# A change to a kernel

A Trainium2 kernel in Tile. Each change is traced through the code before it is run; then its result is given, and at the end why.

## The inputs

From the reference program:

~~~python
kernel_name = 'mk_conv_preact_d2_conv_nhwc192_2ff76a'
~~~

The reference program's inputs, by name, type and shape:

~~~text
x: float32 [4, 64, 64, 192]
L0_conv_in_proj_weight: float32 [768, 192]
L0_conv_out_proj_weight: float32 [192, 384]
L0_conv_x_proj_weight: float32 [4, 44, 384]
L0_conv_dt_projs_weight: float32 [4, 384, 12]
L0_conv_dt_projs_bias: float32 [4, 384]
L0_conv_A_logs: float32 [1536, 16]
L0_conv_Ds: float32 [1536]
L0_conv_out_norm_weight: float32 [384]
L0_conv_out_norm_bias: float32 [384]
L1_conv_W_in: float32 [192, 768]
L1_conv_conv_w: float32 [384, 1, 3, 3]
L1_conv_conv_b: float32 [384]
L1_conv_W_x: float32 [384, 44]
L1_conv_W_dt: float32 [12, 384]
L1_conv_b_dt: float32 [384]
L1_conv_A_log: float32 [384, 16]
L1_conv_D_param: float32 [384]
L1_conv_W_out: float32 [384, 192]
L1_conv_gamma: float32 [384]
L1_conv_beta: float32 [384]
~~~

## The kernel

This version passes the check below. Parts that the changes do not touch are left out, as marked.

~~~python
import math
from contextlib import ExitStack
import numpy as np
import concourse.bass as bass
import concourse.tile as tile
from concourse import mybir
from concourse._compat import with_exitstack
F32 = mybir.dt.float32
AF = mybir.ActivationFunctionType
ALU = mybir.AluOpType
NB, HW, CH = 4, 64, 192
L = HW * HW
DI, NS, DR, KD = 384, 16, 12, 4
ND = DI // 128
CB, NC2 = 96, 2
LC = 512
NCH = L // LC
NG = 2
NXD = DR + 2 * NS
NX = 64
NJ = LC // 128
LN_1E12 = math.log(1e12)
GN_EPS = 1e-5
ALL_ZERO = -105.0
def bc(ap, axis, n):
    ap = ap.unsqueeze(axis)
    shape = list(ap.shape)
    shape[axis] = n
    return ap.to_broadcast(shape)
class Layer:
    def __init__(self, tc, ctx, consts, second, w, scratch, alive=None):
        nc = tc.nc
        self.tc, self.second, self.w = tc, second, w
        self.alive = alive
        self.ident, self.group, self.onesm, self.one = consts
        self.xg_dram, self.bc_pool = scratch
        self.n_xp = 1 if second else KD
        wp = ctx.enter_context(tc.tile_pool(name=f"w{second:d}", bufs=1))
        def load(name, shape):
            t = wp.tile(shape, F32, name=f"{name}_{second:d}")
            nc.sync.dma_start(t, w[name])
            return t
        self.w_xp = load("w_xp", [128, ND, self.n_xp, NXD])
        self.w_dt = load("w_dt", [DR, self.n_xp, DI])
        self.b_dt = load("b_dt", [128, self.n_xp, ND])
        self.gamma = load("gamma", [128, ND])
        self.beta = load("beta", [128, ND])
        self.A = load("A_log", [128, self.n_xp, ND, NS])
        nc.scalar.activation(self.A, self.A, AF.Exp)
        nc.vector.tensor_scalar_mul(self.A, self.A, -1.0)
        if alive is not None:
            self.A_max = wp.tile([128, ND], F32, name="A_max")
            nc.vector.tensor_reduce(self.A_max, self.A[:, 0], mybir.AxisListType.X, ALU.max)
        d = load("D", [128, self.n_xp, ND])
        self.dsum = wp.tile([128, ND], F32, name=f"dsum_{second:d}")
        if second:
            self.cw = load("conv_w", [128, ND, 9])
            self.cb = load("conv_b", [128, ND])
            nc.vector.tensor_scalar_mul(self.dsum, d[:, 0, :], float(KD))
        else:
            nc.vector.tensor_add(self.dsum, d[:, 0, :], d[:, 1, :])
            nc.vector.tensor_add(self.dsum, self.dsum, d[:, 2, :])
            nc.vector.tensor_add(self.dsum, self.dsum, d[:, 3, :])
        self.ln_eps = wp.tile([128, 1], F32, name=f"ln_eps_{second:d}")
        nc.vector.memset(self.ln_eps, 1e-5 if second else 1e-6)
        self.gn_eps = wp.tile([128, 1], F32, name=f"gn_eps_{second:d}")
        nc.vector.memset(self.gn_eps, GN_EPS)
        self.ln_q = wp.tile([128, 1], F32, name=f"ln_q_{second:d}")
        nc.vector.memset(self.ln_q, LN_1E12)
    def run(self, src, dst):
        tc = self.tc
        with tc.tile_pool(name="u", bufs=1) as pu:
            self.u = pu.tile([128, ND, L], F32, name="u")
            self.project(src)
            with tc.tile_pool(name="y", bufs=1) as py:
                self.y = py.tile([128, ND, L], F32, name="y")
                self.scans()
                self.finish(src, dst)
    def project(self, src):
        nc, tc, second = self.tc.nc, self.tc, self.second
        with ExitStack() as ctx:
            pool = lambda name, bufs, **k: ctx.enter_context(tc.tile_pool(name=name, bufs=bufs, **k))
# ... lines 83 to 85 left out
            w_in = ps.tile([CB, NC2, 2 * DI], F32, name="w_in")
            nc.sync.dma_start(w_in, self.w["w_in"])
            xT = px.tile([CB, NC2, L], F32, name="xT")
            stats = ps.tile([CB, NC2, NCH, nc.vector.BN_STATS_DIM], F32, name="stats")
            for t in range(NCH):
                xl = pl.tile([128, LC // 128, CH], F32, name="xl")
                nc.sync.dma_start(xl, src[t * LC : (t + 1) * LC, :].rearrange("(j p) c -> p j c", p=128))
                for i in range(NC2):
                    tp = pt.tile([CB, LC], F32, name="tp")
# ... lines 95 to 98 left out
            mv = ps.tile([CB, NC2, 2], F32, name="mv")
            for i in range(NC2):
                nc.vector.bn_aggr(mv[:, i, :], stats[:, i].rearrange("p t s -> p (t s)"))
            g1 = pt.tile([CB, 2 * NC2], F32, name="g1", tag="tp")
            nc.tensor.matmul(g1, self.group, mv.rearrange("p i s -> p (i s)"), start=True, stop=True)
            gs = ps.tile([CB, NC2, 2], F32, name="gs")
            nc.vector.tensor_copy(gs.rearrange("p i s -> p (i s)"), g1)
            dm = ps.tile([CB, NC2], F32, name="dm")
            nc.vector.tensor_sub(dm, mv[:, :, 0], gs[:, :, 0])
            nc.vector.tensor_mul(dm, dm, dm)
            g2 = pt.tile([CB, NC2], F32, name="g2", tag="tp")
            nc.tensor.matmul(g2, self.group, dm, start=True, stop=True)
            rs = ps.tile([CB, NC2], F32, name="rs")
# ... lines 112 to 118 left out
            def in_proj(e, t):
                pp = pm.tile([128, LC], F32, name="pp")
                for i in range(NC2):
                    nc.tensor.matmul(
                        pp,
                        w_in[:, i, e * 128 : (e + 1) * 128],
                        xT[:, i, t * LC : (t + 1) * LC],
                        start=(i == 0),
                        stop=(i == NC2 - 1),
                    )
                return pp
            if second:
                pd, pc = pool("dg", 2), pool("pad", 2)
                rows = LC // HW
                for e in range(ND):
                    dg = pd.tile([128, 9, 128], F32, name="dg")
                    for tap in range(9):
                        nc.vector.tensor_scalar_mul(dg[:, tap, :], self.ident, self.cw[:, e, tap : tap + 1])
                    pad = pc.tile([128, HW + 2, HW + 2], F32, name="pad")
# ... lines 138 to 143 left out
                    for t in range(NCH):
                        cp = pm.tile([128, LC], F32, name="pp")
# ... lines 146 to 159 left out
            for t in range(NCH):
                zg = pl.tile([128, ND, LC], F32, name="zg", bufs=2)
# ... lines 162 to 164 left out
    def scans(self):
        nc, tc, second = self.tc.nc, self.tc, self.second
        with ExitStack() as ctx:
            pool = lambda name, bufs, **k: ctx.enter_context(tc.tile_pool(name=name, bufs=bufs, **k))
# ... lines 169 to 172 left out
            def view(t, k, c):
                if k % 2 == 0:
                    return t[..., c * LC : (c + 1) * LC].rearrange("... (a b) -> ... a b", b=HW)
                n = LC // HW
                order = "p d (h w) -> p d w h" if len(t.shape) == 3 else "p (h w) -> p w h"
                v = t.rearrange(order, w=HW)
                return v[:, :, c * n : (c + 1) * n, :] if len(t.shape) == 3 else v[:, c * n : (c + 1) * n, :]
            def fold(ap):
                return ap.rearrange("... (a b) -> ... a b", b=HW)
            def along(ap, k):
                return ap if k < 2 else ap[:, ::-1]
            def last(ap, k):
                return ap[..., LC - 1 : LC] if k < 2 else ap[..., 0:1]
            cum_before = {}
# ... lines 187 to 190 left out
            def prepare(k, c, first):
                ws = 0 if second else k
                xp = ps_x.tile([NXD, LC], F32, name="xp")
                for d in range(ND):
                    nc.tensor.matmul(
                        xp, self.w_xp[:, d, ws, :], view(self.u[:, d, :], k, c), start=(d == 0), stop=(d == ND - 1)
                    )
                xd = pv.tile([NXD, LC], F32, name="xd")
                nc.scalar.copy(xd, xp)
                rows = self.bc_pool.tile([2 * NS, LC], F32, name="rows")
                nc.sync.dma_start(rows, xd[DR:NXD, :])
                dt = pv.tile([128, ND, LC], F32, name="dt")
                e = pv.tile([128, ND, LC], F32, name="dtu")
                w = pv.tile([128, ND, LC], F32, name="cum", bufs=2 if second else 1)
                for d in range(ND):
                    dp = ps_d.tile([128, LC], F32, name="dp")
                    nc.tensor.matmul(
                        dp, self.w_dt[:, ws, d * 128 : (d + 1) * 128], xd[0:DR, :], start=True, stop=True
                    )
                    bias = self.b_dt[:, ws, d : d + 1]
                    nc.scalar.activation(dt[:, d, :], dp, AF.Relu, bias=bias)
                    nc.scalar.activation(e[:, d, :], dp, AF.Abs, bias=bias)
                nc.scalar.activation(e, e, AF.Exp, scale=-1.0)
                nc.scalar.activation(w, e, AF.Identity, bias=self.one)
                nc.vector.scalar_tensor_tensor(e, w, 1.0, e, ALU.subtract, ALU.subtract)
                nc.scalar.activation(w, w, AF.Ln)
                nc.vector.tensor_sub(w, w, e)
                nc.vector.tensor_add(dt, dt, w)
                dtu = e
                for d in range(ND):
                    nc.vector.tensor_mul(fold(dtu[:, d, :]), fold(dt[:, d, :]), view(self.u[:, d, :], k, c))
                if second:
                    cum = w
                    for d in range(ND):
                        nc.vector.tensor_tensor_scan(
                            along(cum[:, d, :], k),
                            self.one.to_broadcast([128, LC]),
                            along(dt[:, d, :], k),
                            0.0 if first else last(cum_before["cum"][:, d, :], k),
                            ALU.mult,
                            ALU.add,
                        )
                    cum_before["cum"] = cum
                    if short:
                        end = pv.tile([128, ND, 1], F32, name="end")
                        nc.vector.tensor_mul(end, last(cum, k), self.A_max.unsqueeze(2))
                        top = pv.tile([128, 1], F32, name="top")
                        nc.vector.tensor_reduce(
                            top, end.rearrange("p d o -> p (d o)"), mybir.AxisListType.X, ALU.max
                        )
                        nc.vector.tensor_max(self.alive, self.alive, top)
                return dt, dtu, w, rows
# ... lines 243 to 248 left out
            for at, (k, c, first) in enumerate(items):
                ws = 0 if second else k
                dt, dtu, cum, rows = ready
                yp = [ps_y.tile([128, LC], F32, name="yp") for _ in range(ND)]
                for g in range(NS // NG):
                    bct = pb.tile([128, NG, 2, LC], F32, name="bct")
# ... lines 255 to 258 left out
                    a = pw.tile([128, NG, ND, LC], F32, name="a")
                    x = pw.tile([128, NG, ND, LC], F32, name="x")
# ... lines 261 to 291 left out
                    carry[g] = pk.tile([128, NG, ND], F32, name=f"carry{g}")
# ... lines 293 to 313 left out
    def finish(self, src, dst):
        nc, tc = self.tc.nc, self.tc
        with ExitStack() as ctx:
            pool = lambda name, bufs, **k: ctx.enter_context(tc.tile_pool(name=name, bufs=bufs, **k))
            pl, pw = pool("fl", 2), pool("fw", 2)
            pm = pool("fm", 4, space=bass.MemoryType.PSUM)
            po = pool("fo", 4, space=bass.MemoryType.PSUM)
            nj = LC // 128
            w_out = ctx.enter_context(tc.tile_pool(name="fc", bufs=1)).tile([128, ND, CH], F32, name="w_out")
            nc.sync.dma_start(w_out, self.w["w_out"])
            for t in range(NCH):
                pos = lambda a: a[t * LC : (t + 1) * LC, :].rearrange("(j p) c -> p j c", p=128)
                zg = pl.tile([128, ND, LC], F32, name="zg")
                nc.sync.dma_start(zg, self.xg_dram[t])
                xl = pl.tile([128, nj, CH], F32, name="xl")
                nc.sync.dma_start(xl, pos(src))
                yt = self.y[:, :, t * LC : (t + 1) * LC]
                mean = pm.tile([128, LC], F32, name="mean", tag="m")
                for d in range(ND):
                    nc.tensor.matmul(mean, self.onesm, yt[:, d, :], start=(d == 0), stop=(d == ND - 1))
                dif = pw.tile([128, ND, LC], F32, name="dif")
                nc.vector.tensor_sub(dif, yt, bc(mean, 1, ND))
                sq = pw.tile([128, ND, LC], F32, name="sq")
                nc.scalar.activation(sq, dif, AF.Square)
                var = pm.tile([128, LC], F32, name="var", tag="m")
                for d in range(ND):
                    nc.tensor.matmul(var, self.onesm, sq[:, d, :], start=(d == 0), stop=(d == ND - 1))
                rs = pw.tile([128, LC], F32, name="rs")
                nc.scalar.activation(rs, var, AF.Sqrt, bias=self.ln_eps)
                nc.vector.reciprocal(rs, rs)
                nc.vector.tensor_mul(dif, dif, bc(rs, 1, ND))
                for d in range(ND):
                    nc.vector.tensor_scalar(
                        dif[:, d, :], dif[:, d, :], self.gamma[:, d : d + 1], self.beta[:, d : d + 1], ALU.mult, ALU.add
                    )
                nc.vector.tensor_mul(dif, dif, zg)
                ot = pw.tile([128, nj, CH], F32, name="ot")
                for j in range(nj):
                    op = po.tile([128, CH], F32, name="op")
                    for d in range(ND):
                        nc.tensor.matmul(
                            op,
                            dif[:, d, j * 128 : (j + 1) * 128],
                            w_out[:, d, :],
                            start=(d == 0),
                            stop=(d == ND - 1),
                        )
                    nc.vector.tensor_add(ot[:, j, :], op, xl[:, j, :])
                nc.sync.dma_start(pos(dst), ot)
class FirstLayer:
    def __init__(self, tc, ctx, consts, w, gate, bc_pool, dram):
        nc = tc.nc
        self.tc, self.w = tc, w
        self.ident, self.group, self.one = consts
        self.gate, self.bc_pool = gate, bc_pool
        self.uT_dram, self.y_dram = dram
        wp = ctx.enter_context(tc.tile_pool(name="wf", bufs=1))
        def load(name, shape):
            t = wp.tile(shape, F32, name=f"{name}_f")
            nc.sync.dma_start(t, w[name])
            return t
        self.w_xp = load("w_xq", [128, ND, KD, NX])
        self.w_dt = load("w_dtb", [DR + 1, KD, DI])
        self.gamma = load("gamma", [128, ND])
        self.beta = load("beta", [128, ND])
        self.A = load("A_log", [128, KD, ND, NS])
        nc.scalar.activation(self.A, self.A, AF.Exp)
        nc.vector.tensor_scalar_mul(self.A, self.A, -1.0)
        self.xbias = load("x_bias", [NX, 1])
        self.ln_eps = wp.tile([128, 1], F32, name="ln_eps_f")
        nc.vector.memset(self.ln_eps, 1e-6)
        self.gn_eps = wp.tile([128, 1], F32, name="gn_eps_f")
        nc.vector.memset(self.gn_eps, GN_EPS)
    def run(self, src, dst):
        with self.tc.tile_pool(name="u", bufs=1) as pu:
            self.u = pu.tile([128, ND, L], F32, name="u")
            self.project(src)
            self.scans()
        self.finish(src, dst)
    def project(self, src):
        nc, tc = self.tc.nc, self.tc
        with ExitStack() as ctx:
            pool = lambda name, bufs, **k: ctx.enter_context(tc.tile_pool(name=name, bufs=bufs, **k))
            px, pl, ps = pool("xT", 1), pool("ld", 3), pool("st", 1)
            pm = pool("pm", 4, space=bass.MemoryType.PSUM)
            pt = pool("pt", 2, space=bass.MemoryType.PSUM)
            pq = pool("pq", 2, space=bass.MemoryType.PSUM)
            w_in = ps.tile([CB, NC2, 2 * DI], F32, name="w_in")
            nc.sync.dma_start(w_in, self.w["w_in"])
            d4 = ps.tile([128, KD, DI], F32, name="d4")
            nc.sync.dma_start(d4, self.w["D_rows"].partition_broadcast(128))
            dsum = ps.tile([128, DI], F32, name="dsum")
# ... lines 406 to 408 left out
            xT = px.tile([CB, NC2, L], F32, name="xT")
            stats = ps.tile([CB, NC2, NCH, nc.vector.BN_STATS_DIM], F32, name="stats")
            for t in range(NCH):
                xl = pl.tile([128, LC // 128, CH], F32, name="xl")
                nc.sync.dma_start(xl, src[t * LC : (t + 1) * LC, :].rearrange("(j p) c -> p j c", p=128))
                for i in range(NC2):
                    tp = pt.tile([CB, LC], F32, name="tp")
                    for j in range(LC // 128):
                        nc.tensor.transpose(tp[:, j * 128 : (j + 1) * 128], xl[:, j, i * CB : (i + 1) * CB], self.ident)
                    nc.scalar.copy(xT[:, i, t * LC : (t + 1) * LC], tp)
                    nc.vector.bn_stats(stats[:, i, t, :], tp)
            mv = ps.tile([CB, NC2, 2], F32, name="mv")
            for i in range(NC2):
                nc.vector.bn_aggr(mv[:, i, :], stats[:, i].rearrange("p t s -> p (t s)"))
            g1 = pt.tile([CB, 2 * NC2], F32, name="g1", tag="tp")
            nc.tensor.matmul(g1, self.group, mv.rearrange("p i s -> p (i s)"), start=True, stop=True)
            gs = ps.tile([CB, NC2, 2], F32, name="gs")
            nc.vector.tensor_copy(gs.rearrange("p i s -> p (i s)"), g1)
            dm = ps.tile([CB, NC2], F32, name="dm")
            nc.vector.tensor_sub(dm, mv[:, :, 0], gs[:, :, 0])
            nc.vector.tensor_mul(dm, dm, dm)
            g2 = pt.tile([CB, NC2], F32, name="g2", tag="tp")
            nc.tensor.matmul(g2, self.group, dm, start=True, stop=True)
            rs = ps.tile([CB, NC2], F32, name="rs")
            nc.vector.tensor_add(rs, gs[:, :, 1], g2)
            nc.scalar.activation(rs, rs, AF.Sqrt, bias=self.gn_eps[:CB])
            nc.vector.reciprocal(rs, rs)
            for t in range(NCH):
                for i in range(NC2):
                    part = xT[:, i, t * LC : (t + 1) * LC]
                    nc.vector.tensor_scalar(part, part, gs[:, i, 0:1], rs[:, i : i + 1], ALU.subtract, ALU.mult)
            def in_proj(e, t):
                pp = pm.tile([128, LC], F32, name="pp")
                for i in range(NC2):
                    nc.tensor.matmul(
                        pp,
                        w_in[:, i, e * 128 : (e + 1) * 128],
                        xT[:, i, t * LC : (t + 1) * LC],
                        start=(i == 0),
                        stop=(i == NC2 - 1),
                    )
                return pp
            for t in range(NCH):
                for e in range(ND):
                    nc.scalar.copy(self.u[:, e, t * LC : (t + 1) * LC], in_proj(e, t))
                ut = pl.tile([128, NJ, DI], F32, name="ut", bufs=2)
                du = pl.tile([128, NJ, DI], F32, name="du", bufs=2)
                for j in range(NJ):
                    q = pq.tile([128, DI], F32, name="q")
                    for e in range(ND):
                        at = t * LC + j * 128
                        nc.tensor.transpose(q[:, e * 128 : (e + 1) * 128], self.u[:, e, at : at + 128], self.ident)
                    nc.scalar.copy(ut[:, j, :], q)
                    nc.vector.tensor_mul(du[:, j, :], q, dsum)
                rows = lambda a: a[t * LC : (t + 1) * LC, :].rearrange("(j p) e -> p j e", p=128)
                nc.sync.dma_start(rows(self.uT_dram), ut)
                nc.sync.dma_start(rows(self.y_dram), du)
            for t in range(NCH):
                zg = pl.tile([128, ND, LC], F32, name="zg", bufs=2)
# ... lines 468 to 470 left out
    def scans(self):
        nc, tc = self.tc.nc, self.tc
        with ExitStack() as ctx:
            pool = lambda name, bufs, **k: ctx.enter_context(tc.tile_pool(name=name, bufs=bufs, **k))
            p1, p2, p3, p4 = pool("b1", 1), pool("b2", 2), pool("b3", 3), pool("b4", 4)
            pk = pool("ca", 2)
            ps_y = pool("psy", 1, space=bass.MemoryType.PSUM)
            ps_x = pool("psx", 3, space=bass.MemoryType.PSUM)
            ps_m = pool("psm", 2, space=bass.MemoryType.PSUM)
            ident = self.ident
            n8 = LC // HW
            def view(t, k, c):
                if k % 2 == 0:
                    return t[:, c * LC : (c + 1) * LC].rearrange("p (a b) -> p a b", b=HW)
                return t.rearrange("p (h w) -> p w h", w=HW)[:, c * n8 : (c + 1) * n8, :]
            def along(ap, k):
                return ap if k < 2 else ap[:, ::-1]
            def last(ap, k):
                return ap[..., LC - 1 : LC] if k < 2 else ap[..., 0:1]
            def rows(tile_, dram, k, c):
                if k % 2 == 0:
                    return [(tile_, dram[c * LC : (c + 1) * LC, :].rearrange("(j p) e -> p j e", p=128))]
                v = dram.rearrange("(h w) e -> w h e", w=HW)[c * n8 : (c + 1) * n8]
                v = v.rearrange("(j s) h e -> s h j e", s=2)
                return [(tile_[s * HW : (s + 1) * HW], v[s]) for s in range(2)]
            def load(name, dram, k, c):
                t = p1.tile([128, NJ, DI], F32, name=name)
                for to, of in rows(t, dram, k, c):
                    nc.sync.dma_start(to, of)
                return t
            class Item:
                def __init__(self, k, c):
                    self.k, self.c = k, c
                    self.yold = None
                    self.first = c == (0 if k < 2 else NCH - 1)
                def project(self, d):
                    if d == 0:
                        self.xp = ps_m.tile([NX, LC], F32, name="xp", tag="m")
                    u = view(self_u[:, d, :], self.k, self.c)
                    nc.tensor.matmul(self.xp, w_xp[:, d, self.k, :], u, start=(d == 0), stop=(d == ND - 1))
                def rows_out(self):
                    self.xd = p2.tile([NX, LC], F32, name="xd")
                    nc.vector.tensor_scalar(self.xd, self.xp, xbias, None, ALU.add)
                    self.rows = bc_pool.tile([NS, LC], F32, name="rows")
                    nc.sync.dma_start(self.rows, self.xd[48:64, :])
                    self.uT = load("uT", uT_dram, self.k, self.c)
                    bp = ps_m.tile([128, NJ, NS], F32, name="bp", tag="m")
                    for j in range(NJ):
                        nc.tensor.transpose(bp[:, j, :], self.xd[32:48, j * 128 : (j + 1) * 128], ident[32:48, 32:48])
                    self.bT = p2.tile([128, NJ, NS], F32, name="bT")
                    nc.vector.tensor_copy(self.bT, bp)
                def dt_rows(self, d):
                    dp = ps_m.tile([128, LC], F32, name="dp", tag="m")
                    w = w_dt[:, self.k, d * 128 : (d + 1) * 128]
                    nc.tensor.matmul(dp, w, self.xd[0 : DR + 1, :], start=True, stop=True)
                    return dp
                def absolute(self, d):
                    if d == 0:
                        self.e = p1.tile([128, ND, LC], F32, name="e")
                    nc.scalar.activation(self.e[:, d, :], self.dt_rows(d), AF.Abs)
                def exp(self):
                    nc.scalar.activation(self.e, self.e, AF.Exp, scale=-1.0)
                def plus(self):
                    self.wl = p1.tile([128, ND, LC], F32, name="wl")
                    self.dt = p2.tile([128, ND, LC], F32, name="dt")
                    nc.gpsimd.tensor_scalar(self.wl, self.e, 1.0, 1.0, ALU.add, ALU.mult)
                    nc.gpsimd.tensor_scalar(self.dt, self.wl, -1.0, 1.0, ALU.add, ALU.mult)
                def log(self):
                    nc.scalar.activation(self.wl, self.wl, AF.Ln)
                    nc.gpsimd.tensor_tensor(self.e, self.e, self.dt, ALU.subtract)
                def total(self):
                    nc.gpsimd.tensor_tensor(self.e, self.e, self.wl, ALU.add)
                def delta(self, d):
                    dp = self.dt_rows(d)
                    nc.vector.scalar_tensor_tensor(self.dt[:, d, :], dp, 0.0, self.e[:, d, :], ALU.max, ALU.add)
                def turn(self, b):
                    if b == 0:
                        self.dtuT = p2.tile([128, NJ * DI], F32, name="dtuT")
                    tp = ps_m.tile([128, LC], F32, name="tp", tag="m")
                    for i in range(NJ):
                        j, d = divmod(b * NJ + i, ND)
                        nc.tensor.transpose(
                            tp[:, i * 128 : (i + 1) * 128], self.dt[:, d, j * 128 : (j + 1) * 128], ident
                        )
                    part = slice(b * LC, (b + 1) * LC)
                    nc.vector.tensor_mul(self.dtuT[:, part], tp, self.uT.rearrange("p j e -> p (j e)")[:, part])
                def steps(self):
                    s = lambda f, *a: (lambda: f(*a))
                    return {
                        0: [s(self.project, 0), s(self.project, 1)],
                        1: [s(self.project, 2), self.rows_out],
                        3: [s(self.absolute, 0)],
                        4: [s(self.absolute, 1), s(self.absolute, 2)],
                        5: [self.exp],
                        6: [self.plus],
                        7: [self.log],
                        8: [self.total],
                        9: [s(self.delta, 0)],
                        10: [s(self.delta, 1), s(self.delta, 2)],
                        11: [s(self.turn, 0)],
                        12: [s(self.turn, 1)],
                        13: [s(self.turn, 2)],
                    }
            self_u, w_xp, w_dt, xbias = self.u, self.w_xp, self.w_dt, self.xbias
            bc_pool, uT_dram = self.bc_pool, self.uT_dram
            items = []
            for k in (0, 1):
                for i in range(NCH):
                    pair = [Item(k, i), Item(k + 2, NCH - 1 - i)]
                    items += pair if i < NCH // 2 else pair[::-1]
            nxt = {id(p): q for p, q in zip(items, items[1:])}
            flat = [(it, n) for it in items for n in range(NS)]
            N = len(flat)
            carry, xTs, xs, as_, hs, cs = {}, {}, {}, {}, {}, {}
            def b_product(g):
                it, n = flat[g]
                xTs[g] = p3.tile([128, NJ, DI], F32, name="xT")
                for j in range(NJ):
                    nc.scalar.mul(xTs[g][:, j, :], it.dtuT[:, j * DI : (j + 1) * DI], it.bT[:, j, n : n + 1])
            def c_rows(g):
                it, n = flat[g]
                cs[g] = p3.tile([128, 2, LC], F32, name="bct")
                nc.sync.dma_start(cs[g], it.rows[n : n + 2, :].partition_broadcast(128))
            def decay(g):
                it, n = flat[g]
                as_[g] = p3.tile([128, ND, LC], F32, name="a")
                for d in range(ND):
                    scale = self.A[:, it.k, d, n : n + 1]
                    nc.scalar.activation(as_[g][:, d, :], it.dt[:, d, :], AF.Exp, scale=scale)
            def turn_x(g, d):
                xs[g, d] = ps_x.tile([128, LC], F32, name="x")
                for j in range(NJ):
                    nc.tensor.transpose(
                        xs[g, d][:, j * 128 : (j + 1) * 128], xTs[g][:, j, d * 128 : (d + 1) * 128], ident
                    )
            def scan(g, d):
                it, n = flat[g]
                if d == 0:
                    hs[g] = p4.tile([128, ND, LC], F32, name="h")
                nc.vector.tensor_tensor_scan(
                    along(hs[g][:, d, :], it.k),
                    along(as_[g][:, d, :], it.k),
                    along(xs.pop((g, d)), it.k),
                    0.0 if it.first else carry[it.k, n][:, d : d + 1],
                    ALU.mult,
                    ALU.add,
                )
            def c_product(g):
                it, n = flat[g]
                kept = carry[it.k, n] = pk.tile([128, ND], F32, name=f"carry{it.k // 2}_{n}")
                nc.gpsimd.tensor_copy(kept.unsqueeze(2), last(hs[g], it.k))
                nc.gpsimd.tensor_tensor(hs[g], hs[g], bc(cs[g - n % 2][:, n % 2, :], 1, ND), ALU.mult)
            def start_y(it, b):
                if b == 0:
                    it.yp = [ps_y.tile([128, LC], F32, name=f"yp{i}") for i in range(ND)]
                yo = it.yold.rearrange("p j e -> p (j e)")[:, b * LC : (b + 1) * LC]
                nc.tensor.matmul(it.yp[b], ident, yo, start=True, stop=False, skip_group_check=True)
            def add_y(g, b):
                it, n = flat[g]
                for i in range(NJ):
                    j, d = divmod(b * NJ + i, ND)
                    nc.tensor.matmul(
                        it.yp[b][:, i * 128 : (i + 1) * 128],
                        hs[g][:, d, j * 128 : (j + 1) * 128],
                        ident,
                        start=False,
                        stop=n == NS - 1,
                        is_transpose=True,
                        skip_group_check=True,
                    )
            def end_y(it, b):
                if b == 0:
                    it.yt = p1.tile([128, NJ, DI], F32, name="yt")
                nc.vector.tensor_copy(it.yt.rearrange("p j e -> p (j e)")[:, b * LC : (b + 1) * LC], it.yp[b])
                if b == ND - 1:
                    for of, to in rows(it.yt, self.y_dram, it.k, it.c):
                        nc.sync.dma_start(to, of)
            with tc.manual_schedule(engines={nc.tensor.engine, nc.scalar.engine, nc.vector.engine, nc.gpsimd.engine}):
                tc.keep_in_program_order(nc.scalar.preload_act_table_set("natural_log_exp_and_others"))
                todo = items[0].steps()
                for n in sorted(todo):
                    for f in todo[n]:
                        f()
                items[0].yold = load("yold", self.y_dram, items[0].k, items[0].c)
                c_rows(0)
                b_product(0)
                b_product(1)
# ... lines 658 to 660 left out
                late = []
                for g in range(N + 3):
                    it, n = flat[g] if g < N else (None, g - N)
                    before = flat[g - 4][0] if g >= 4 and n < 4 else None
                    if g < N and n == 0:
                        todo = nxt[id(it)].steps() if id(it) in nxt else {}
                    if g + 2 < N and (g + 2) % 2 == 0:
                        c_rows(g + 2)
                    if g + 2 < N:
                        b_product(g + 2)
                    if g + 1 < N:
                        decay(g + 1)
                    adds = []
                    if n == 3 and it is not None:
                        adds = [lambda b=b: start_y(it, b) for b in range(ND)]
                    ready = [x for x in late if x <= g - 2 and (n != 2 or flat[x][0] is not it)][:2]
                    for x in ready:
                        adds += [lambda b=b, x=x: add_y(x, b) for b in range(ND)]
                        late.remove(x)
                    share = -(-len(adds) // ND)
                    for d in range(ND):
                        if g < N:
                            scan(g, d)
                        if n == 2 and before is not None:
                            end_y(before, d)
                        if g + 1 < N:
                            turn_x(g + 1, d)
                        for f in adds[d * share : (d + 1) * share]:
                            f()
                    if g < N:
                        c_product(g)
                        late.append(g)
                        for f in todo.pop(n, []):
                            f()
                        q = nxt.get(id(it))
                        if n == 5 and q is not None and q.k % 2 == it.k % 2:
                            q.yold = load("yold", self.y_dram, q.k, q.c)
                        elif n == 2 and it.yold is None:
                            it.yold = load("yold", self.y_dram, it.k, it.c)
    def finish(self, src, dst):
        nc, tc = self.tc.nc, self.tc
        with ExitStack() as ctx:
            pool = lambda name, bufs, **k: ctx.enter_context(tc.tile_pool(name=name, bufs=bufs, **k))
            pl, pw = pool("fl", 3), pool("fw", 2)
            pm = pool("fm", 4, space=bass.MemoryType.PSUM)
            po = pool("fo", 4, space=bass.MemoryType.PSUM)
            w_out = ctx.enter_context(tc.tile_pool(name="fc", bufs=1)).tile([128, ND, CH], F32, name="w_out")
            nc.sync.dma_start(w_out, self.w["w_out"])
            for t in range(NCH):
                pos = lambda a: a[t * LC : (t + 1) * LC, :].rearrange("(j p) c -> p j c", p=128)
                yt = pl.tile([128, NJ, DI], F32, name="yt")
                nc.sync.dma_start(yt, pos(self.y_dram))
                zg = pl.tile([128, ND, LC], F32, name="zg")
                nc.sync.dma_start(zg, self.gate[t])
                xl = pl.tile([128, NJ, CH], F32, name="xl")
                nc.sync.dma_start(xl, pos(src))
                st = pw.tile([128, NJ, nc.vector.BN_STATS_DIM], F32, name="st")
                mv = pw.tile([128, NJ, 2], F32, name="mv")
                for j in range(NJ):
                    nc.vector.bn_stats(st[:, j, :], yt[:, j, :])
                    nc.vector.bn_aggr(mv[:, j, :], st[:, j, :])
                rs = pw.tile([128, NJ], F32, name="rs")
                nc.scalar.activation(rs, mv[:, :, 1], AF.Sqrt, bias=self.ln_eps)
                nc.vector.reciprocal(rs, rs)
                for j in range(NJ):
                    nc.vector.tensor_scalar(
                        yt[:, j, :], yt[:, j, :], mv[:, j, 0:1], rs[:, j : j + 1], ALU.subtract, ALU.mult
                    )
                v = pw.tile([128, ND, LC], F32, name="v")
                for d in range(ND):
                    vp = pm.tile([128, LC], F32, name="vp")
                    for j in range(NJ):
                        nc.tensor.transpose(
                            vp[:, j * 128 : (j + 1) * 128], yt[:, j, d * 128 : (d + 1) * 128], self.ident
                        )
                    nc.scalar.activation(
                        v[:, d, :], vp, AF.Identity, bias=self.beta[:, d : d + 1], scale=self.gamma[:, d : d + 1]
                    )
                nc.vector.tensor_mul(v, v, zg)
                ot = pw.tile([128, NJ, CH], F32, name="ot")
                for j in range(NJ):
                    op = po.tile([128, CH], F32, name="op")
                    for d in range(ND):
                        nc.tensor.matmul(
                            op, v[:, d, j * 128 : (j + 1) * 128], w_out[:, d, :], start=(d == 0), stop=(d == ND - 1)
                        )
                    nc.vector.tensor_add(ot[:, j, :], op, xl[:, j, :])
                nc.sync.dma_start(pos(dst), ot)
@with_exitstack
def two_layer_vmamba(ctx: ExitStack, tc, x, out, ident, group, w0, w1):
    nc = tc.nc
    cp = ctx.enter_context(tc.tile_pool(name="const", bufs=1))
    dr = ctx.enter_context(tc.tile_pool(name="dram", bufs=1, space=bass.MemoryType.DRAM))
    bc_pool = ctx.enter_context(tc.tile_pool(name="rows", bufs=3, space=bass.MemoryType.DRAM))
    ident_t = cp.tile([128, 128], F32, name="ident")
    nc.sync.dma_start(ident_t, ident)
    group_t = cp.tile([CB, CB], F32, name="group")
    nc.sync.dma_start(group_t, group)
    onesm = cp.tile([128, 128], F32, name="onesm")
    nc.vector.memset(onesm, 1.0 / DI)
    one = cp.tile([128, 1], F32, name="one")
    nc.vector.memset(one, 1.0)
    mid = [dr.tile([L, CH], F32, name=f"mid{b}") for b in range(NB)]
    gate = dr.tile([NCH, 128, ND, LC], F32, name="gate")
    consts = (ident_t, group_t, onesm, one)
    with ExitStack() as c0:
        uT = dr.tile([L, DI], F32, name="uT")
        y = dr.tile([L, DI], F32, name="y")
        layer = FirstLayer(tc, c0, (ident_t, group_t, one), w0, gate, bc_pool, (uT, y))
        for b in range(NB):
            layer.run(x[b], mid[b])
    alive = cp.tile([128, 1], F32, name="alive")
    nc.vector.memset(alive, -3.0e38)
    with ExitStack() as c1:
        layer = Layer(tc, c1, consts, True, w1, (gate, bc_pool), alive)
        for b in range(NB):
            layer.run(mid[b], out[b])
    flag = cp.tile([1, 1], mybir.dt.int32, name="flag")
    with tc.tile_pool(name="alive", bufs=1, space=bass.MemoryType.PSUM) as pa:
        row = pa.tile([1, 128], F32, name="row")
        nc.tensor.transpose(row, alive, ident_t)
        top = cp.tile([1, 1], F32, name="top_all")
        nc.vector.tensor_reduce(top, row, mybir.AxisListType.X, ALU.max)
        nc.vector.tensor_scalar(top, top, ALL_ZERO, None, ALU.is_gt)
        nc.vector.tensor_copy(flag, top)
    more = nc.values_load(flag, min_val=0, max_val=1, skip_runtime_bounds_check_because="it is 0 or 1")
    with tc.If(more > 0):
        with ExitStack() as c2:
            layer = Layer(tc, c2, consts, True, w1, (gate, bc_pool))
            for b in range(NB):
                layer.run(mid[b], out[b])
def _arrays(i):
    c = lambda a: np.ascontiguousarray(a)
    a = {name: np.asarray(v) for name, v in i.items()}
    order = list(range(DR)) + [DR + t * NS + n for n in range(NS) for t in range(2)]
    chan = lambda v: c(v.reshape(ND, 128).T)
    def layer(p, w_in, xp, w_dt, b_dt, a_log, d, w_out, gamma, beta):
        k = xp.shape[0]
        return {
            f"{p}w_in": c(w_in.reshape(NC2, CB, 2 * DI).transpose(1, 0, 2)),
            f"{p}w_xp": c(xp[:, order, :].reshape(k, NXD, ND, 128).transpose(3, 2, 0, 1)),
            f"{p}w_dt": c(w_dt.transpose(2, 0, 1)),
            f"{p}b_dt": c(b_dt.reshape(k, ND, 128).transpose(2, 0, 1)),
            f"{p}A_log": c(a_log.reshape(k, ND, 128, NS).transpose(2, 0, 1, 3)),
            f"{p}D": c(d.reshape(k, ND, 128).transpose(2, 0, 1)),
            f"{p}w_out": c(w_out.reshape(ND, 128, CH).transpose(1, 0, 2)),
            f"{p}gamma": chan(gamma),
            f"{p}beta": chan(beta),
        }
    f, s = (lambda n: a["L0_conv_" + n]), (lambda n: a["L1_conv_" + n])
    r = {
        "x": c(a["x"].reshape(NB, L, CH)),
        "ident": np.eye(128, dtype=np.float32),
        "group": np.kron(np.eye(CB // 6), np.full((6, 6), 1 / 6)).astype(np.float32),
    }
# ... lines 816 to 819 left out
    r |= layer(
        "w1_", s("W_in"), s("W_x").T[None], s("W_dt").T[None], s("b_dt")[None],
        s("A_log"), s("D_param"), s("W_out"), s("gamma"), s("beta"),
    )
# ... lines 824 to 837 left out
def kernel(**inputs):
# ... lines 839 to 842 left out
    aps = {
        n[3:]: nc.dram_tensor(n, v.shape, mybir.dt.from_np(v.dtype), kind="ExternalInput").ap()
        for n, v in arrays.items()
    }
    out = nc.dram_tensor("out_0", (NB, L, CH), F32, kind="ExternalOutput").ap()
# ... lines 848 to 853 left out
~~~

## The check

Each version is built for the chip and then run in the instruction-level simulator with its race detector on. The run must end, and the outputs must be finite and agree with the reference within bounds. A version can fail by a data race, a semaphore race, a deadlock, NaN or inf, wrong values, a read of memory that it has not written, or a refusal by the build. The simulator fills memory that was never written with NaN and refuses most reads of bytes that still belong to an earlier tile. Tile gives a tile its slot at its first write; tiles of one tag take their slots in the order in which the code first writes them, while other ready work may be reordered; a deadlock over slots is found when the kernel is built.

## Change 1, to the kernel above

~~~diff
--- before.py
+++ after.py
@@ -472,7 +472,7 @@
         nc, tc = self.tc.nc, self.tc
         with ExitStack() as ctx:
             pool = lambda name, bufs, **k: ctx.enter_context(tc.tile_pool(name=name, bufs=bufs, **k))
-            p1, p2, p3, p4 = pool("b1", 1), pool("b2", 2), pool("b3", 3), pool("b4", 4)
+            p1, p2, p3, p5 = pool("b1", 1), pool("b2", 2), pool("b3", 3), pool("b5", 5)
             pk = pool("ca", 2)
             ps_y = pool("psy", 1, space=bass.MemoryType.PSUM)
             ps_x = pool("psx", 3, space=bass.MemoryType.PSUM)
@@ -502,6 +502,7 @@
                 def __init__(self, k, c):
                     self.k, self.c = k, c
                     self.yold = None
+                    self.dp = [None] * ND
                     self.first = c == (0 if k < 2 else NCH - 1)
                 def project(self, d):
                     if d == 0:
@@ -513,64 +514,71 @@
                     nc.vector.tensor_scalar(self.xd, self.xp, xbias, None, ALU.add)
                     self.rows = bc_pool.tile([NS, LC], F32, name="rows")
                     nc.sync.dma_start(self.rows, self.xd[48:64, :])
-                    self.uT = load("uT", uT_dram, self.k, self.c)
-                    bp = ps_m.tile([128, NJ, NS], F32, name="bp", tag="m")
+                def turn_b(self):
+                    self.bp = ps_m.tile([128, NJ, NS], F32, name="bp", tag="m")
                     for j in range(NJ):
-                        nc.tensor.transpose(bp[:, j, :], self.xd[32:48, j * 128 : (j + 1) * 128], ident[32:48, 32:48])
+                        part = self.xd[32:48, j * 128 : (j + 1) * 128]
+                        nc.tensor.transpose(self.bp[:, j, :], part, ident[32:48, 32:48])
+                def keep_b(self):
                     self.bT = p2.tile([128, NJ, NS], F32, name="bT")
-                    nc.vector.tensor_copy(self.bT, bp)
+                    nc.vector.tensor_copy(self.bT, self.bp)
                 def dt_rows(self, d):
-                    dp = ps_m.tile([128, LC], F32, name="dp", tag="m")
+                    self.dp[d] = ps_m.tile([128, LC], F32, name="dp", tag="m")
                     w = w_dt[:, self.k, d * 128 : (d + 1) * 128]
-                    nc.tensor.matmul(dp, w, self.xd[0 : DR + 1, :], start=True, stop=True)
-                    return dp
+                    nc.tensor.matmul(self.dp[d], w, self.xd[0 : DR + 1, :], start=True, stop=True)
                 def absolute(self, d):
                     if d == 0:
                         self.e = p1.tile([128, ND, LC], F32, name="e")
-                    nc.scalar.activation(self.e[:, d, :], self.dt_rows(d), AF.Abs)
+                    nc.scalar.activation(self.e[:, d, :], self.dp[d], AF.Abs)
                 def exp(self):
                     nc.scalar.activation(self.e, self.e, AF.Exp, scale=-1.0)
                 def plus(self):
                     self.wl = p1.tile([128, ND, LC], F32, name="wl")
+                    nc.gpsimd.tensor_scalar(self.wl, self.e, 1.0, 1.0, ALU.add, ALU.mult)
+                def minus(self):
                     self.dt = p2.tile([128, ND, LC], F32, name="dt")
-                    nc.gpsimd.tensor_scalar(self.wl, self.e, 1.0, 1.0, ALU.add, ALU.mult)
                     nc.gpsimd.tensor_scalar(self.dt, self.wl, -1.0, 1.0, ALU.add, ALU.mult)
                 def log(self):
                     nc.scalar.activation(self.wl, self.wl, AF.Ln)
+                def rest(self):
                     nc.gpsimd.tensor_tensor(self.e, self.e, self.dt, ALU.subtract)
                 def total(self):
                     nc.gpsimd.tensor_tensor(self.e, self.e, self.wl, ALU.add)
                 def delta(self, d):
-                    dp = self.dt_rows(d)
-                    nc.vector.scalar_tensor_tensor(self.dt[:, d, :], dp, 0.0, self.e[:, d, :], ALU.max, ALU.add)
+                    nc.vector.scalar_tensor_tensor(
+                        self.dt[:, d, :], self.dp[d], 0.0, self.e[:, d, :], ALU.max, ALU.add
+                    )
+                def load_u(self):
+                    self.uT = load("uT", uT_dram, self.k, self.c)
                 def turn(self, b):
                     if b == 0:
+                        self.tp = [None] * ND
                         self.dtuT = p2.tile([128, NJ * DI], F32, name="dtuT")
-                    tp = ps_m.tile([128, LC], F32, name="tp", tag="m")
+                    self.tp[b] = ps_m.tile([128, LC], F32, name="tp", tag="m")
                     for i in range(NJ):
                         j, d = divmod(b * NJ + i, ND)
                         nc.tensor.transpose(
-                            tp[:, i * 128 : (i + 1) * 128], self.dt[:, d, j * 128 : (j + 1) * 128], ident
+                            self.tp[b][:, i * 128 : (i + 1) * 128], self.dt[:, d, j * 128 : (j + 1) * 128], ident
                         )
+                def times_u(self, b):
                     part = slice(b * LC, (b + 1) * LC)
-                    nc.vector.tensor_mul(self.dtuT[:, part], tp, self.uT.rearrange("p j e -> p (j e)")[:, part])
+                    nc.vector.tensor_mul(
+                        self.dtuT[:, part], self.tp[b], self.uT.rearrange("p j e -> p (j e)")[:, part]
+                    )
                 def steps(self):
                     s = lambda f, *a: (lambda: f(*a))
-                    return {
-                        0: [s(self.project, 0), s(self.project, 1)],
-                        1: [s(self.project, 2), self.rows_out],
-                        3: [s(self.absolute, 0)],
-                        4: [s(self.absolute, 1), s(self.absolute, 2)],
-                        5: [self.exp],
-                        6: [self.plus],
-                        7: [self.log],
-                        8: [self.total],
-                        9: [s(self.delta, 0)],
-                        10: [s(self.delta, 1), s(self.delta, 2)],
-                        11: [s(self.turn, 0)],
-                        12: [s(self.turn, 1)],
-                        13: [s(self.turn, 2)],
-                    }
+                    r = [(2, d, "pe", s(self.project, d)) for d in range(ND)]
+                    r += [(2, 3, "dve", self.rows_out), (2, 3, "pe", self.turn_b), (2, 4, "dve", self.keep_b)]
+                    for d in range(ND):
+                        r += [(2, 9 + d, "pe", s(self.dt_rows, d)), (2, 10 + d, "act", s(self.absolute, d))]
+                    r += [(2, 13, "act", self.exp), (2, 14, "pool", self.plus), (2, 14, "pool", self.load_u)]
+                    r += [(2, 15, "pool", self.minus), (1, 0, "act", self.log)]
+                    r += [(1, 1, "pool", self.rest), (1, 4, "pool", self.total)]
+                    for d in range(ND):
+                        r += [(1, 6 + d, "pe", s(self.dt_rows, d)), (1, 7 + d, "dve", s(self.delta, d))]
+                    for b in range(ND):
+                        r += [(1, 10 + b, "pe", s(self.turn, b)), (1, 11 + b, "dve", s(self.times_u, b))]
+                    return r
             self_u, w_xp, w_dt, xbias = self.u, self.w_xp, self.w_dt, self.xbias
             bc_pool, uT_dram = self.bc_pool, self.uT_dram
             items = []
@@ -578,7 +586,6 @@
                 for i in range(NCH):
                     pair = [Item(k, i), Item(k + 2, NCH - 1 - i)]
                     items += pair if i < NCH // 2 else pair[::-1]
-            nxt = {id(p): q for p, q in zip(items, items[1:])}
             flat = [(it, n) for it in items for n in range(NS)]
             N = len(flat)
             carry, xTs, xs, as_, hs, cs = {}, {}, {}, {}, {}, {}
@@ -606,7 +613,7 @@
             def scan(g, d):
                 it, n = flat[g]
                 if d == 0:
-                    hs[g] = p4.tile([128, ND, LC], F32, name="h")
+                    hs[g] = p5.tile([128, ND, LC], F32, name="h")
                 nc.vector.tensor_tensor_scan(
                     along(hs[g][:, d, :], it.k),
                     along(as_[g][:, d, :], it.k),
@@ -615,10 +622,11 @@
                     ALU.mult,
                     ALU.add,
                 )
+                if d == ND - 1:
+                    kept = carry[it.k, n] = pk.tile([128, ND], F32, name=f"carry{it.k // 2}_{n}")
+                    nc.vector.tensor_reduce(kept, last(hs[g], it.k), mybir.AxisListType.X, ALU.max)
             def c_product(g):
                 it, n = flat[g]
-                kept = carry[it.k, n] = pk.tile([128, ND], F32, name=f"carry{it.k // 2}_{n}")
-                nc.gpsimd.tensor_copy(kept.unsqueeze(2), last(hs[g], it.k))
                 nc.gpsimd.tensor_tensor(hs[g], hs[g], bc(cs[g - n % 2][:, n % 2, :], 1, ND), ALU.mult)
             def start_y(it, b):
                 if b == 0:
@@ -647,10 +655,17 @@
                         nc.sync.dma_start(to, of)
             with tc.manual_schedule(engines={nc.tensor.engine, nc.scalar.engine, nc.vector.engine, nc.gpsimd.engine}):
                 tc.keep_in_program_order(nc.scalar.preload_act_table_set("natural_log_exp_and_others"))
-                todo = items[0].steps()
-                for n in sorted(todo):
-                    for f in todo[n]:
-                        f()
+                plan = {}
+                for i, it in enumerate(items):
+                    for ahead, n, engine, f in it.steps():
+                        if i < ahead:
+                            f()
+                        else:
+                            plan.setdefault((i - ahead) * NS + n, []).append((engine, f))
+                def prepare(g, engine):
+                    for e, f in plan.get(g, []):
+                        if e == engine:
+                            f()
                 items[0].yold = load("yold", self.y_dram, items[0].k, items[0].c)
                 c_rows(0)
                 b_product(0)
@@ -658,45 +673,48 @@
                 decay(0)
                 for d in range(ND):
                     turn_x(0, d)
+                LAG = 3
                 late = []
-                for g in range(N + 3):
-                    it, n = flat[g] if g < N else (None, g - N)
-                    before = flat[g - 4][0] if g >= 4 and n < 4 else None
-                    if g < N and n == 0:
-                        todo = nxt[id(it)].steps() if id(it) in nxt else {}
-                    if g + 2 < N and (g + 2) % 2 == 0:
-                        c_rows(g + 2)
+                for g in range(N + LAG + 1):
+                    i, n = divmod(g, NS)
+                    it = items[i] if g < N else None
+                    before = items[i - 1] if i > 0 else None
+                    prepare(g, "act")
                     if g + 2 < N:
+                        if g % 2 == 0:
+                            c_rows(g + 2)
                         b_product(g + 2)
                     if g + 1 < N:
                         decay(g + 1)
-                    adds = []
-                    if n == 3 and it is not None:
-                        adds = [lambda b=b: start_y(it, b) for b in range(ND)]
-                    ready = [x for x in late if x <= g - 2 and (n != 2 or flat[x][0] is not it)][:2]
-                    for x in ready:
-                        adds += [lambda b=b, x=x: add_y(x, b) for b in range(ND)]
+                    adds = [[] for _ in range(ND)]
+                    if n == LAG and it is not None:
+                        for b in range(ND):
+                            adds[b].append((start_y, it, b))
+                    for x in [x for x in late if x <= g - LAG and (n > LAG or x // NS < i)][:2]:
+                        for b in range(ND):
+                            adds[b].append((add_y, x, b))
                         late.remove(x)
-                    share = -(-len(adds) // ND)
                     for d in range(ND):
                         if g < N:
                             scan(g, d)
-                        if n == 2 and before is not None:
-                            end_y(before, d)
+                        if d == 0:
+                            prepare(g, "dve")
+                        if before is not None and (n, d) in ((LAG - 1, 1), (LAG - 1, 2), (LAG, 0)):
+                            end_y(before, (n - LAG + 1) * ND + d - 1)
+                            if (n, d) == (LAG, 0) and it is not None and it.yold is None:
+                                it.yold = load("yold", self.y_dram, it.k, it.c)
                         if g + 1 < N:
                             turn_x(g + 1, d)
-                        for f in adds[d * share : (d + 1) * share]:
-                            f()
+                        for f, *a in adds[d]:
+                            f(*a)
                     if g < N:
+                        prepare(g, "pe")
                         c_product(g)
                         late.append(g)
-                        for f in todo.pop(n, []):
-                            f()
-                        q = nxt.get(id(it))
-                        if n == 5 and q is not None and q.k % 2 == it.k % 2:
+                        prepare(g, "pool")
+                        if n == 5 and i + 1 < len(items) and items[i + 1].k % 2 == it.k % 2:
+                            q = items[i + 1]
                             q.yold = load("yold", self.y_dram, q.k, q.c)
-                        elif n == 2 and it.yold is None:
-                            it.yold = load("yold", self.y_dram, it.k, it.c)
     def finish(self, src, dst):
         nc, tc = self.tc.nc, self.tc
         with ExitStack() as ctx:
~~~

### Trace

**Step 1. Hunks in order.**
- Pool `b4` (4) becomes `b5` (5): tag `h` gains one 6144-byte slot.
- `Item` gains `self.dp`. `rows_out` is split; `turn_b` writes PSUM tag `m` and `keep_b` writes `bT` (pool `b2`). `uT` moves to `load_u`.
- `dt_rows`, `absolute`, `delta`, `turn`, `times_u`, `log`/`rest` are separated per engine; `plus`/`minus` are split, both on GpSimd. They touch tags `m`, `e`, `wl`, `dt`, `dtuT`.
- `steps` becomes a list of (items ahead, n, engine, function).
- `nxt` is removed.
- `scan` takes `h` from `p5`. The carry moves from a GpSimd copy to a VectorE `tensor_reduce`.
- The prologue builds `plan` and defines `prepare`.
- The main loop has `LAG = 3`, per-engine `prepare`, new `adds` and new `end_y` timing.

**Step 2. Space.** Bytes per partition: `u` 49152; `b1` (uT, e, wl, yt, yold) 30720; `b2` (xd 2048, bT 256, dt 6144, dtuT 6144, twice) 29184; `b3` (xT, bct, a, three times) 49152; `h` 30720; carries 32 tags × 2 × 32 = 2048; `wf` about 10.1 KB; constants about 1.4 KB. The sum is near 202.6 KB. The Trainium skill's SBUF page gives about 208 KiB usable, so it fits. PSUM is 3 + 3 + 2 = 8 banks, unchanged.

**Step 3. Prologue.** `if i < ahead: f()` runs all of item 0's steps and the ahead-2 steps of item 1. Item 0's list order is project, rows_out, turn_b, keep_b, dt_rows/absolute, exp, plus, load_u, minus, log, rest, total, delta, turn, times_u, so each name is set before it is read. Item 1's part up to `minus` follows item 0's last `times_u`, so single-slot `e`, `wl` and `uT` are free. After the prologue `bT` has two tiles, those of items 0 and 1.

**Step 4. Tag `m`, two slots, one period of 16 trips.** PE order: xp (n 0), bp (n 3), dp0, dp1, dp2 of item i+1 (n 6, 7, 8), D0 of item i+2 (n 9), then T0, D1 (n 10), T1, D2 (n 11), T2 (n 12). Item i+1 precedes item i+2 in each `plan` list. dp0 reuses xp, read by `rows_out` at n 3. dp1 reuses bp, read at n 4. dp2 needs `delta(0)`, emitted at n 7. D0 needs `delta(1)` at n 8. T0 needs `delta(2)` at n 9. D1 needs `absolute(0)`, emitted at the head of trip 10. T1, D2 and T2 follow the same pattern. Each previous reader is emitted before the new writer, so this tag is sound.

**Step 5. Single-slot tags.** `e` of item j lives from trip 16(j-2)+10 to `delta(2)` at 16(j-1)+9; the next starts one trip later. `wl` lives from n 14 to n 4 of the next item. `uT` is loaded at n 14 and last read by `times_u(2)` at n 13 of the next item, before the next load. These close by those numbers.

**Step 6. Two-slot tags.** Does any tile live past two items?
- `xd`: written at 16(j-2)+3, last read by `dt_rows(2)` at 16(j-1)+8. Item j+2 writes at 16j+3. Fine.
- `dt`: written by `minus` at 16(j-2)+15, last read by `decay(16j+15)`, emitted in trip 16j+14. Item j+2 writes in trip 16j+15. Just fits.
- `dtuT`: written at 16(j-1)+11, last read by `b_product(16j+15)` in trip 16j+13; item j+2 writes at 16(j+1)+11. Fine.
- `rows` is in DRAM; item j+3 writes at 16(j+1)+3, after the last `c_rows` of item j. Fine.
- `bT`: `(2, 4, "dve", self.keep_b)` writes item j+2's tile in trip 16j+4. Item j's tile is read by `it.bT[:, j, n : n + 1]` in `b_product` until trip 16j+13. That needs three slots, and `self.bT = p2.tile(...)` gives two.

**Step 7. Does the `bT` shortage only delay, or does it block?** Take trip 4. The slots hold items 0 and 1. After `scan(4, 0)`, `prepare(4, "dve")` emits item 2's `keep_b`, the first write of the third `bT`. Its slot must come from item 0, whose later readers are `b_product(7)` to `b_product(15)`, emitted in trips 5 to 13 on ScalarE.

VectorE is in `manual_schedule(engines={...})`, so `keep_b` stays ahead of `scan(4, 1)`. ScalarE can run on only a little: `b_product(7)` takes the `xT` slot of 4, already transposed in trip 3. `b_product(8)` takes the slot of 5, which is released after `turn_x(5, 2)`. Tag `x` has three PSUM slots: `turn_x(5, 0)` takes that of (4, 0), and `turn_x(5, 1)` needs `scan(4, 1)` to have read (4, 1). That scan stands behind `keep_b`.

So `keep_b` waits for `b_product(15)`, which is behind `b_product(8)` on ScalarE, which waits for `turn_x(5, 2)` on TensorE, behind `turn_x(5, 1)`, which waits for `scan(4, 1)` on VectorE, behind `keep_b`. The cycle is closed. Reordering on the sync queue touches none of its members.

**Step 8. Remaining places.** `tensor_reduce(kept, last(hs[g]))` reduces [128, 3, 1] along X to [128, 3], a one-element max, which is a copy. `c_product`, emitted later, overwrites `h` only after that read, a tracked dependency. `end_y` indices are 0, 1, 2 for (2,1), (2,2), (3,0). The last `add_y` of the old item is at n 2 with `adds[b]`: b 0 goes out before `end_y(0)` at d 1, b 1 at d 1, b 2 at d 2, each ahead of its `end_y`. `start_y` at n 3 follows `end_y(2)`. With five `h` slots, `scan(5)` needs `add_y(0)`, emitted in trip 4. None of these adds a fault.

**Step 9. Weighing.** The only fault found is the two-slot `bT` tag with a three-item lifetime. It is met at trip 4 of the first image, on every schedule that keeps program order on the four engines. Slot deadlocks are found at build time, before any value is produced. Some lines of `project` and the setup are left out, but none bears on `bT`. The forecast is a deadlock.

Verdict before the run: it deadlocks (chance of passing: 3 in 100).

### Result

The version deadlocked.

~~~text
DeadlockException: Deadlock detected!
Tile uT_1575 (needed by I-1576, InstDMACopy from kernel.py::499) is waiting for a slot of tag 'uT' (without tag= or offset=, a tile's tag is its name) of pool 'b1' (bufs=1); all of that tag's slots are held by uT_846.
Tile bT_1045 (needed by I-1046, InstTensorCopy from kernel.py::524) is waiting for a slot of tag 'bT' (without tag= or offset=, a tile's tag is its name) of pool 'b2' (bufs=2); all of that tag's slots are held by bT_768, bT_831.
Tile x_1061 (needed by I-1062, InstMatmult from kernel.py::610) is waiting for a slot of tag 'x' (without tag= or offset=, a tile's tag is its name) of pool 'psx' (bufs=3); all of that tag's slots are held by x_1011, x_1020, x_1047.
Tile bct_1230 (needed by I-1231, InstDMACopy from kernel.py::600) is waiting for a slot of tag 'bct' (without tag= or offset=, a tile's tag is its name) of pool 'b3' (bufs=3); all of that tag's slots are held by bct_1032, bct_1137, bct_952.
Tile yold_1915 (needed by I-1916, InstDMACopy from kernel.py::499) is waiting for a slot of tag 'yold' (without tag= or offset=, a tile's tag is its name) of pool 'b1' (bufs=1); all of that tag's slots are held by yold_1135.
Tile xT_1139 (needed by I-1140, InstActivation from kernel.py::596) is waiting for a slot of tag 'xT' (without tag= or offset=, a tile's tag is its name) of pool 'b3' (bufs=3); all of that tag's slots are held by xT_1034, xT_1092, xT_986.
If the tiles on a line above must be live at the same time, raise bufs= for their tag or give some of them another tag.
  line 867, in kernel: with tile.TileContext(nc) as tc:
~~~

## Trying a fix

Steps 6 and 7 found it. `bT_1045`, needed by the `InstTensorCopy` of `keep_b`, is item 2's tile; `bT_768` and `bT_831` are those of items 0 and 1. `x_1061` and `xT_1139` are the stops at `turn_x(5, 1)` and `b_product(8)`. Taking `bT` from `p3` supplies the third slot.

~~~diff
--- before.py
+++ after.py
@@ -521,5 +521,5 @@
                         nc.tensor.transpose(self.bp[:, j, :], part, ident[32:48, 32:48])
                 def keep_b(self):
-                    self.bT = p2.tile([128, NJ, NS], F32, name="bT")
+                    self.bT = p3.tile([128, NJ, NS], F32, name="bT")
                     nc.vector.tensor_copy(self.bT, self.bp)
                 def dt_rows(self, d):
~~~

With three slots, item j+3 writes `bT` in trip 16j+20, after item j's last read in trip 16j+13, so `keep_b` finds a slot already freed by earlier code. The tag grows from 512 to 768 bytes per partition; the total stays near 203 KB of about 212,800 bytes. The other tags, the carries and the `end_y` order recount as sound, so a hidden second fault, perhaps in left-out lines, is the main risk. Chance of passing: 92 in 100.

The patched version passed the check.

The run confirms that a third `bT` slot lets the build finish and the outputs agree; the patched version was not run on a chip. The run does not test the order of the stops behind `keep_b`. The patch cures the fault for the check. It keeps the two-item lookahead and gives up 256 bytes per partition. Moving `keep_b` alone to a trip after the last `b_product` read would leave `bp` holding one of the two slots of tag `m` until `keep_b` has read it.

## Why change 1 failed

The rule that decides the case is that a tile gets its slot at its first write and holds it until its last use, read or write, is done. A wait for a slot is harmless when the readers of the tile that holds it can all run without the waiting instruction; here they cannot, because program order on the engines, together with the waits for slots of `x` and `xT`, puts them behind it.

In the kernel before the change, `1: [s(self.project, 2), self.rows_out],` ran one item ahead, so the next first write of `bT` came only after every read of the tile two items back. Two slots sufficed there.

On a chip. The build stops while the instructions are being ordered, so no program exists and nothing reaches a chip.

The trace in hindsight. The forecast of a deadlock was right. Step 6 found the lifetime of three items and step 7 decided the case by following the ring through ScalarE, TensorE and VectorE. The tiles that the message lists as holding `bT` are the ones that step 7 expected. The patched version keeps the lines that steps 4, 5 and 8 judged, so its pass bears out their verdicts for the check. The finding on `bT` rested on printed lines alone.

To carry over. When a change prepares an item further ahead, recount for each tag of that item the trip of its first write and of its last read, and compare the number of live tiles with `bufs`. Where a tile comes up short, follow the wait through the program-ordered engines to see whether it only delays or closes a ring.
